# Chunk normalisation in the WKV phase moved from the vector engine to GpSimd, with new waits and a shared helper

A Trainium2 kernel in raw Bass, reviewed for correctness before it was run.

## The reference

~~~python
import numpy as np
import jax
import jax.numpy as jnp
def _softmax(x, axis=-1):
    return jax.nn.softmax(x, axis=axis)
def _gelu(x):
    return jax.nn.gelu(x, approximate=True)
def _silu(x):
    return jax.nn.silu(x)
def _sigmoid(x):
    return jax.nn.sigmoid(x)
def _layernorm(x, axis=-1, eps=1e-05):
    m = jnp.mean(x, axis=axis, keepdims=True)
    v = jnp.var(x, axis=axis, keepdims=True)
    return (x - m) / jnp.sqrt(v + eps)
def _scatter_add(tgt, idx, src, axis=0):
    return tgt.at[idx].add(src)
def _segment_sum(src, seg, n):
    return jax.ops.segment_sum(src, seg, n)
kernel_name = 'mk_seq_preln_d2_jaxref_r8_e67c14'
def setup_inputs(seed: int=0):
    np.random.seed(seed)
    _w = jnp.asarray
    def _L0_attn_setup():
        import jax, jax.numpy as jnp
        import numpy as np
        HEADS, DK, DV = (16, 16, 64)
        EPS = 1e-12
        def l2norm(t):
            n = jnp.linalg.norm(t, axis=-1, keepdims=True)
            return t / jnp.maximum(n, EPS)
        def tanh_norm(t):
            n = jnp.linalg.norm(t, axis=-1, keepdims=True)
            return jnp.tanh(n) * (t / jnp.maximum(n, EPS))
        def split_heads(x, h):
            b, n, hd = x.shape
            return x.reshape(b, n, h, hd // h).transpose(0, 2, 1, 3)
        key = jax.random.key(seed)
        k1, k2, k3, k4 = jax.random.split(key, 4)
        b, n, dim = (2, 256, 128)
        tokens = jax.random.normal(k1, (b, n, dim), dtype=jnp.float32)
        Wq = jax.random.normal(k2, (dim, DK * HEADS), dtype=jnp.float32) * 0.02
        Wkv = jax.random.normal(k3, (dim, (DK + DV) * HEADS), dtype=jnp.float32) * 0.02
        Wout = jax.random.normal(k4, (DV * HEADS, dim), dtype=jnp.float32) * 0.02
        return {'tokens': tokens, 'Wq': Wq, 'Wkv': Wkv, 'Wout': Wout}
    _L0_attn_in = _L0_attn_setup()
    def _L0_ffn_setup():
        import jax, jax.numpy as jnp
        import numpy as np
        DIM = 128
        HIDDEN = 384
        SCALE = 1.0 / 127.0
        def _dequant(w_int, dtype):
            return w_int.astype(dtype) * jnp.asarray(SCALE, dtype)
        key = jax.random.key(seed)
        k_x, k_g, k_u, k_d = jax.random.split(key, 4)
        x = jax.random.normal(k_x, (4, 256, DIM), dtype=jnp.float32)
        w_gate = jax.random.randint(k_g, (HIDDEN, DIM), -127, 128, dtype=jnp.int32)
        w_up = jax.random.randint(k_u, (HIDDEN, DIM), -127, 128, dtype=jnp.int32)
        w_down = jax.random.randint(k_d, (DIM, HIDDEN), -127, 128, dtype=jnp.int32)
        return {'x': x, 'w_gate': w_gate, 'w_up': w_up, 'w_down': w_down}
    _L0_ffn_in = _L0_ffn_setup()
    def _L1_attn_setup():
        import jax, jax.numpy as jnp
        import numpy as np
        import math
        D_MODEL = 128
        LAYER_ID = 6
        NUM_LAYERS = 12
        B, T = (8, 256)
        MIN_P = -1e+38
        def _init_params():
            C = D_MODEL
            r01 = LAYER_ID / (NUM_LAYERS - 1)
            r1a0 = 1.0 - LAYER_ID / NUM_LAYERS
            h = np.arange(C, dtype=np.float32)
            decay_speed = -5.0 + 8.0 * (h / (C - 1)) ** (0.7 + 1.3 * r01)
            zigzag = ((np.arange(C) + 1) % 3 - 1).astype(np.float32) * 0.5
            U = np.float32(math.log(0.3)) + zigzag
            xx = (np.arange(C, dtype=np.float32) / C).reshape(1, 1, C)
            tmk = xx ** r1a0
            tmv = xx ** r1a0 + 0.3 * r01
            tmr = xx ** (0.5 * r1a0)
            return (jnp.asarray(decay_speed), jnp.asarray(U), jnp.asarray(tmk, jnp.float32), jnp.asarray(tmv, jnp.float32), jnp.asarray(tmr, jnp.float32))
        def _wkv(W, U, k, v):
            w = -jnp.exp(W)
            Bb, Tt, Cc = k.shape
            aa0 = jnp.zeros((Bb, Cc), k.dtype)
            bb0 = jnp.zeros((Bb, Cc), k.dtype)
            pp0 = jnp.full((Bb, Cc), MIN_P, k.dtype)
            def step(carry, kv_t):
                aa, bb, pp = carry
                kt, vt = kv_t
                ww = U + kt
                p = jnp.maximum(pp, ww)
                e1 = jnp.exp(pp - p)
                e2 = jnp.exp(ww - p)
                y = (e1 * aa + e2 * vt) / (e1 * bb + e2)
                ww2 = pp + w
                p2 = jnp.maximum(ww2, kt)
                e1b = jnp.exp(ww2 - p2)
                e2b = jnp.exp(kt - p2)
                return ((e1b * aa + e2b * vt, e1b * bb + e2b, p2), y)
            kT = jnp.swapaxes(k, 0, 1)
            vT = jnp.swapaxes(v, 0, 1)
            _, yT = jax.lax.scan(step, (aa0, bb0, pp0), (kT, vT))
            return jnp.swapaxes(yT, 0, 1)
        def _reference_tuple_inner(x, W, U, time_mix_k, time_mix_v, time_mix_r, Wk, Wv, Wr, Wo):
            xs = jnp.pad(x, ((0, 0), (1, 0), (0, 0)))[:, :-1]
            xk = x * time_mix_k + xs * (1.0 - time_mix_k)
            xv = x * time_mix_v + xs * (1.0 - time_mix_v)
            xr = x * time_mix_r + xs * (1.0 - time_mix_r)
            K = jnp.einsum('btc,dc->btd', xk, Wk)
            V = jnp.einsum('btc,dc->btd', xv, Wv)
            R = jnp.einsum('btc,dc->btd', xr, Wr)
            wkv = _wkv(W, U, K, V)
            hidden = jax.lax.stop_gradient(wkv[:, -1, :])
            rwkv = jax.nn.sigmoid(R) * wkv
            output = jnp.einsum('btc,dc->btd', rwkv, Wo)
            return (output, hidden)
        key = jax.random.key(seed)
        k0, k1, k2, k3, k4 = jax.random.split(key, 5)
        W, U, tmk, tmv, tmr = _init_params()
        C = D_MODEL
        s = 1.0 / math.sqrt(C)
        return {'x': jax.random.normal(k0, (B, T, C), jnp.float32), 'W': W, 'U': U, 'time_mix_k': tmk, 'time_mix_v': tmv, 'time_mix_r': tmr, 'Wk': jax.random.normal(k1, (C, C), jnp.float32) * s, 'Wv': jax.random.normal(k2, (C, C), jnp.float32) * s, 'Wr': jax.random.normal(k3, (C, C), jnp.float32) * s, 'Wo': jax.random.normal(k4, (C, C), jnp.float32) * s}
    _L1_attn_in = _L1_attn_setup()
    def _L1_ffn_setup():
        import math
        import jax, jax.numpy as jnp
        import numpy as np
        D_MODEL = 128
        D_HIDDEN = 512
        N_EXPERTS = 8
        TOP_K = 2
        CAPACITY_FACTOR = 1.25
        key = jax.random.key(seed)
        ks = jax.random.split(key, 8)
        s = 0.02
        x = jax.random.normal(ks[0], (4, 256, D_MODEL), dtype=jnp.float32)
        router_w = jax.random.normal(ks[1], (D_MODEL, N_EXPERTS), dtype=jnp.float32) * s
        router_b = jnp.zeros((N_EXPERTS,), dtype=jnp.float32)
        w1 = jax.random.normal(ks[2], (N_EXPERTS, D_MODEL, D_HIDDEN), dtype=jnp.float32) * s
        b1 = jnp.zeros((N_EXPERTS, D_HIDDEN), dtype=jnp.float32)
        w2 = jax.random.normal(ks[3], (N_EXPERTS, D_HIDDEN, D_MODEL), dtype=jnp.float32) * s
        b2 = jnp.zeros((N_EXPERTS, D_MODEL), dtype=jnp.float32)
        return {'x': x, 'router_w': router_w, 'router_b': router_b, 'w1': w1, 'b1': b1, 'w2': w2, 'b2': b2}
    _L1_ffn_in = _L1_ffn_setup()
    _d = {'L0_attn_tokens': _L0_attn_in['tokens'], 'L0_attn_Wq': _L0_attn_in['Wq'], 'L0_attn_Wkv': _L0_attn_in['Wkv'], 'L0_attn_Wout': _L0_attn_in['Wout'], 'L0_ffn_w_gate': _L0_ffn_in['w_gate'], 'L0_ffn_w_up': _L0_ffn_in['w_up'], 'L0_ffn_w_down': _L0_ffn_in['w_down'], 'L1_attn_W': _L1_attn_in['W'], 'L1_attn_U': _L1_attn_in['U'], 'L1_attn_time_mix_k': _L1_attn_in['time_mix_k'], 'L1_attn_time_mix_v': _L1_attn_in['time_mix_v'], 'L1_attn_time_mix_r': _L1_attn_in['time_mix_r'], 'L1_attn_Wk': _L1_attn_in['Wk'], 'L1_attn_Wv': _L1_attn_in['Wv'], 'L1_attn_Wr': _L1_attn_in['Wr'], 'L1_attn_Wo': _L1_attn_in['Wo'], 'L1_ffn_router_w': _L1_ffn_in['router_w'], 'L1_ffn_router_b': _L1_ffn_in['router_b'], 'L1_ffn_w1': _L1_ffn_in['w1'], 'L1_ffn_b1': _L1_ffn_in['b1'], 'L1_ffn_w2': _L1_ffn_in['w2'], 'L1_ffn_b2': _L1_ffn_in['b2']}
    _x0 = _d['L0_attn_tokens']
    _d['L0_attn_tokens'] = jax.random.normal(jax.random.fold_in(jax.random.key(seed), 1), (8, 256, 128), dtype=_x0.dtype)
    del _x0
    return _d
def reference(L0_attn_tokens, L0_attn_Wq, L0_attn_Wkv, L0_attn_Wout, L0_ffn_w_gate, L0_ffn_w_up, L0_ffn_w_down, L1_attn_W, L1_attn_U, L1_attn_time_mix_k, L1_attn_time_mix_v, L1_attn_time_mix_r, L1_attn_Wk, L1_attn_Wv, L1_attn_Wr, L1_attn_Wo, L1_ffn_router_w, L1_ffn_router_b, L1_ffn_w1, L1_ffn_b1, L1_ffn_w2, L1_ffn_b2):
    def _L0_attn_ref(tokens, Wq, Wkv, Wout):
        import jax, jax.numpy as jnp
        import numpy as np
        HEADS, DK, DV = (16, 16, 64)
        EPS = 1e-12
        def l2norm(t):
            n = jnp.linalg.norm(t, axis=-1, keepdims=True)
            return t / jnp.maximum(n, EPS)
        def tanh_norm(t):
            n = jnp.linalg.norm(t, axis=-1, keepdims=True)
            return jnp.tanh(n) * (t / jnp.maximum(n, EPS))
        def split_heads(x, h):
            b, n, hd = x.shape
            return x.reshape(b, n, h, hd // h).transpose(0, 2, 1, 3)
        q = split_heads(tokens @ Wq, HEADS)
        kv = split_heads(tokens @ Wkv, HEADS)
        k, v = (kv[..., :DK], kv[..., DK:])
        q, k, v = (l2norm(q), l2norm(k), l2norm(v))
        sim = jnp.einsum('bhid,bhjd->bhij', q, k)
        attn = jnp.square(jax.nn.relu(sim))
        out = jnp.einsum('bhij,bhjd->bhid', attn, v)
        out = tanh_norm(out)
        b, h, n, d = out.shape
        out = out.transpose(0, 2, 1, 3).reshape(b, n, h * d)
        return out @ Wout
    def _L0_ffn_ref(x, w_gate, w_up, w_down):
        import jax, jax.numpy as jnp
        import numpy as np
        DIM = 128
        HIDDEN = 384
        SCALE = 1.0 / 127.0
        def _dequant(w_int, dtype):
            return w_int.astype(dtype) * jnp.asarray(SCALE, dtype)
        wg = _dequant(w_gate, x.dtype)
        wu = _dequant(w_up, x.dtype)
        wd = _dequant(w_down, x.dtype)
        gate = jnp.einsum('bsd,hd->bsh', x, wg)
        up = jnp.einsum('bsd,hd->bsh', x, wu)
        h = jax.nn.silu(gate) * up
        return jnp.einsum('bsh,dh->bsd', h, wd)
    def _L1_attn_ref(x, W, U, time_mix_k, time_mix_v, time_mix_r, Wk, Wv, Wr, Wo):
        import jax, jax.numpy as jnp
        import numpy as np
        import math
        D_MODEL = 128
        LAYER_ID = 6
        NUM_LAYERS = 12
        B, T = (8, 256)
        MIN_P = -1e+38
        def _init_params():
            C = D_MODEL
            r01 = LAYER_ID / (NUM_LAYERS - 1)
            r1a0 = 1.0 - LAYER_ID / NUM_LAYERS
            h = np.arange(C, dtype=np.float32)
            decay_speed = -5.0 + 8.0 * (h / (C - 1)) ** (0.7 + 1.3 * r01)
            zigzag = ((np.arange(C) + 1) % 3 - 1).astype(np.float32) * 0.5
            U = np.float32(math.log(0.3)) + zigzag
            xx = (np.arange(C, dtype=np.float32) / C).reshape(1, 1, C)
            tmk = xx ** r1a0
            tmv = xx ** r1a0 + 0.3 * r01
            tmr = xx ** (0.5 * r1a0)
            return (jnp.asarray(decay_speed), jnp.asarray(U), jnp.asarray(tmk, jnp.float32), jnp.asarray(tmv, jnp.float32), jnp.asarray(tmr, jnp.float32))
        def _wkv(W, U, k, v):
            w = -jnp.exp(W)
            Bb, Tt, Cc = k.shape
            aa0 = jnp.zeros((Bb, Cc), k.dtype)
            bb0 = jnp.zeros((Bb, Cc), k.dtype)
            pp0 = jnp.full((Bb, Cc), MIN_P, k.dtype)
            def step(carry, kv_t):
                aa, bb, pp = carry
                kt, vt = kv_t
                ww = U + kt
                p = jnp.maximum(pp, ww)
                e1 = jnp.exp(pp - p)
                e2 = jnp.exp(ww - p)
                y = (e1 * aa + e2 * vt) / (e1 * bb + e2)
                ww2 = pp + w
                p2 = jnp.maximum(ww2, kt)
                e1b = jnp.exp(ww2 - p2)
                e2b = jnp.exp(kt - p2)
                return ((e1b * aa + e2b * vt, e1b * bb + e2b, p2), y)
            kT = jnp.swapaxes(k, 0, 1)
            vT = jnp.swapaxes(v, 0, 1)
            _, yT = jax.lax.scan(step, (aa0, bb0, pp0), (kT, vT))
            return jnp.swapaxes(yT, 0, 1)
        def _reference_tuple_inner(x, W, U, time_mix_k, time_mix_v, time_mix_r, Wk, Wv, Wr, Wo):
            xs = jnp.pad(x, ((0, 0), (1, 0), (0, 0)))[:, :-1]
            xk = x * time_mix_k + xs * (1.0 - time_mix_k)
            xv = x * time_mix_v + xs * (1.0 - time_mix_v)
            xr = x * time_mix_r + xs * (1.0 - time_mix_r)
            K = jnp.einsum('btc,dc->btd', xk, Wk)
            V = jnp.einsum('btc,dc->btd', xv, Wv)
            R = jnp.einsum('btc,dc->btd', xr, Wr)
            wkv = _wkv(W, U, K, V)
            hidden = jax.lax.stop_gradient(wkv[:, -1, :])
            rwkv = jax.nn.sigmoid(R) * wkv
            output = jnp.einsum('btc,dc->btd', rwkv, Wo)
            return (output, hidden)
        return _reference_tuple_inner(x, W, U, time_mix_k, time_mix_v, time_mix_r, Wk, Wv, Wr, Wo)[0]
    def _L1_ffn_ref(x, router_w, router_b, w1, b1, w2, b2):
        import math
        import jax, jax.numpy as jnp
        import numpy as np
        D_MODEL = 128
        D_HIDDEN = 512
        N_EXPERTS = 8
        TOP_K = 2
        CAPACITY_FACTOR = 1.25
        B, T, D = x.shape
        N = B * T
        E = N_EXPERTS
        capacity = max(1, math.ceil(N / E * CAPACITY_FACTOR))
        x_flat = x.reshape(N, D)
        logits = x_flat.astype(jnp.float32) @ router_w + router_b
        gates = jax.nn.softmax(logits, axis=-1)
        _, topk_idx = jax.lax.top_k(gates, TOP_K)
        expert_mask = jax.nn.one_hot(topk_idx, E, dtype=jnp.int32).sum(1)
        pos = jnp.cumsum(expert_mask, axis=0) - 1
        expert_mask = expert_mask * (pos < capacity)
        valid = expert_mask > 0
        pos_c = jnp.where(valid, pos, capacity)
        e_idx = jnp.broadcast_to(jnp.arange(E), (N, E))
        dispatched = x_flat[:, None, :] * valid[:, :, None].astype(x.dtype)
        buf = jnp.zeros((E, capacity + 1, D), x.dtype).at[e_idx.ravel(), pos_c.ravel()].add(dispatched.reshape(N * E, D))
        buf = buf[:, :capacity]
        h = jax.nn.gelu(jnp.einsum('ecd,edh->ech', buf, w1) + b1[:, None, :], approximate=False)
        out = jnp.einsum('ech,ehd->ecd', h, w2) + b2[:, None, :]
        pos_g = jnp.minimum(pos_c, capacity - 1)
        gathered = out[e_idx, pos_g]
        weights = (gates * valid).astype(x.dtype)
        y = jnp.einsum('ned,ne->nd', gathered, weights)
        return y.reshape(B, T, D)
    x = L0_attn_tokens
    x = x + _L0_attn_ref(_layernorm(x, axis=-1), L0_attn_Wq, L0_attn_Wkv, L0_attn_Wout)
    x = x + _L0_ffn_ref(_layernorm(x, axis=-1), L0_ffn_w_gate, L0_ffn_w_up, L0_ffn_w_down)
    x = x + _L1_attn_ref(_layernorm(x, axis=-1), L1_attn_W, L1_attn_U, L1_attn_time_mix_k, L1_attn_time_mix_v, L1_attn_time_mix_r, L1_attn_Wk, L1_attn_Wv, L1_attn_Wr, L1_attn_Wo)
    x = x + _L1_ffn_ref(_layernorm(x, axis=-1), L1_ffn_router_w, L1_ffn_router_b, L1_ffn_w1, L1_ffn_b1, L1_ffn_w2, L1_ffn_b2)
    return x
_drawn_inputs = setup_inputs
def setup_inputs(seed=0):
    import zlib
    import numpy as np
    out = dict(_drawn_inputs(seed))
    spreads = {'L1_ffn_router_b': (0.0, 2.0), 'L1_ffn_b1': (0.0, 2.0), 'L1_ffn_b2': (0.0, 2.0)}
    factors = {'L1_attn_W': 8.0,
     'L1_attn_U': 8.0,
     'L1_attn_time_mix_k': 8.0,
     'L1_attn_time_mix_v': 8.0,
     'L1_attn_time_mix_r': 8.0,
     'L1_attn_Wk': 8.0,
     'L1_attn_Wv': 8.0,
     'L1_attn_Wr': 8.0,
     'L1_attn_Wo': 8.0,
     'L1_ffn_router_w': 64.0,
     'L1_ffn_w1': 64.0,
     'L1_ffn_w2': 64.0}
    for name, (base, spread) in spreads.items():
        noise = np.random.default_rng([zlib.crc32(name.encode()), seed]).standard_normal(out[name].shape)
        drawn = base * np.exp(spread * noise) if base else spread * noise
        out[name] = jnp.asarray(drawn.astype(out[name].dtype))
    for name, factor in factors.items():
        out[name] = (out[name] * factor).astype(out[name].dtype)
    return out
~~~

## The kernel before

This version passed the check below.

Parts that the change does not touch are left out, as marked.

~~~python
from contextlib import ExitStack
import concourse.bass as bass
from concourse import mybir
F32 = mybir.dt.float32
BF16 = mybir.dt.bfloat16
I32 = mybir.dt.int32
U32 = mybir.dt.uint32
ALU = mybir.AluOpType
ACT = mybir.ActivationFunctionType
AX = mybir.AxisListType
P = 128
BATCH, T = 8, 256
TOKENS = BATCH * T
TILES = TOKENS // P
TPB = T // P
LN_EPS = 1e-5
HEADS, DK, DV = 16, 16, 64
PAIRS = HEADS // 2
NORM_FLOOR = 1e-24
RSQRT_MAGIC = float(0x5F3759DF)
Q_PART = (0, 0, 1, 1, 0, 2)
K_PART = (0, 1, 0, 1, 2, 0)
COMBOS = len(Q_PART)
# ... lines 24 to 56 left out
def attention_phase(nc, x_in, Wq, Wkv, Wout, ident_in, pick_in, sel_in, parts, x_res, sem_of, load_next, prepare_next, ln_next):
    with ExitStack() as ctx:
        def sb(name, shape, dt=F32):
            return ctx.enter_context(nc.sbuf_tensor("at_" + name, shape, dt))
        def bank(name):
            return ctx.enter_context(nc.psum_tensor("at_" + name, [P, 512], F32))
        sem = sem_of("at")
        QK, V, HQ = 2 * HEADS * DK, HEADS * DV, P // DK
# ... lines 65 to 79 left out
        ln_var = sb("ln_var", [P, TILES])
        xn = sb("xn", [P, TPB, P])
        xnT = [sb(f"xnT{i}", [P, T]) for i in range(2)]
        v_raw = [sb(f"v_raw{i}", [P, TPB, V]) for i in range(2)]
# ... lines 84 to 102 left out
        w_loaded, consts_ready = sem("w_loaded"), sem("consts_ready")
        xn_ready, tx_done, xT_ready = sem("xn_ready"), sem("tx_done"), sem("xT_ready")
        qk_done, sq_ready = sem("qk_done"), sem("sq_ready")
        p1_ready, rest_ready, p2_ready, p3_ready = (
# ... lines 107 to 127 left out
        STACKED = 16 * 2 * COMBOS
# ... lines 129 to 149 left out
        def _(pe):
            mm = nc.tensor.matmul
            def transpose_x(b, bank):
                pe.wait_ge(xn_ready, b.count(1, 1))
                for t in range(TPB):
                    last = nc.tensor.transpose(bank[:, t * P:(t + 1) * P], xn[:, t, :], ident[:, :])
                last.then_inc(tx_done, 1)
            def project_qk(b, s, bank):
                pe.wait_ge(xT_ready, b.count(1, 1))
# ... lines 159 to 337 left out
        def _(act):
# ... lines 339 to 347 left out
            def copy_xT(b, bank):
                act.wait_ge(tx_done, b.count(1, 1))
                act.wait_ge(v_done, b.count(4, -4))
                nc.scalar.copy(xnT[b.par][:, :], bank[:, 0:T]).then_inc(xT_ready, 1)
# ... lines 352 to 449 left out
            copy_fT(At(0, 7), odd)
        @block.vector
        def _(dve):
            v = nc.vector
            def normalize_x(b):
                dve.wait_ge(tx_done, b.count(1))
                for t in range(TPB):
                    at = b.count(TPB, t)
                    last = v.tensor_scalar(xn[:, t, :], x_res[:, bass.ds(at * P, P)],
                                           mv[:, :, :].rearrange("p a c -> p (a c)")[:, bass.ds(at * 2, 1)],
                                           rstd[:, bass.ds(at, 1)], ALU.subtract, ALU.mult)
                last.then_inc(xn_ready, 1)
            def split_rest(b, s, bank):
                at = slice(2 * s, 2 * s + 2)
# ... lines 464 to 580 left out
            def x_stats(first, end, link):
# ... lines 582 to 586 left out
                for t in range(first, end):
                    link.done(v.bn_aggr(mv[:, t, :], stats[:, t, :]))
                link.wait()
                var, r = ln_var[:, first:end], rstd[:, first:end]
                link(v.tensor_scalar(var, mv[:, first:end, 1], LN_EPS, None, ALU.add))
                rsqrt(nc, link, r, var, a[:, first:end], r.bitcast(I32), var.bitcast(I32))
            link = Chain(dve, chain_sems[0])
# ... lines 594 to 632 left out
        @block.gpsimd
        def _(pool):
            g = nc.gpsimd
            pool.wait_ge(w_loaded, 16 * 7)
            g.memset(f_parts[:, :, :], 0.0).then_inc(consts_ready, 1)
            g.tensor_copy(ident16[:, :], ident[:, :]).then_inc(consts_ready, 1)
            g.tensor_copy(sel[:, :, :], sel_f32[:, :, :]).then_inc(consts_ready, 1)
            def scale_v(b, half):
                pool.wait_ge(key_factor_ready, b.count(1, 1))
                for t in range(TPB):
                    heads = v_raw[b.par][:, t, :].rearrange("p (s e d) -> p s e d", e=2, d=DV)[:, 4 * half:4 * half + 4, 1, :]
# ... lines 644 to 646 left out
            def part3(b, s):
                at = slice(2 * s, 2 * s + 2)
                pool.wait_ge(p2_ready, b.count(2, s + 1))
                g.tensor_tensor(part[b.par][2][:, at, :], rest[:, at, :], part[b.par][1][:, at, :],
                                ALU.subtract).then_inc(p3_ready, 1)
            def square(b, s):
                h = 2 * s + 1
                pool.wait_ge(relu_ready, b.count(16, h + 1))
                r = attn[h % 8][:, :, :]
                g.tensor_tensor(r, r, r, ALU.mult).then_inc(attn_odd, 1)
            def square_ob(b, s):
                pool.wait_ge(ob_ready, b.count(8, s + 1))
                o = ob[b.par][:, s, :]
                g.tensor_tensor(osq[b.par][:, s, :], o, o, ALU.mult).then_inc(osq_ready, 1)
# ... lines 661 to 686 left out
            body(b1)
            with pool.Fori(0, 2) as i:
                for c in (2, 3):
                    body(At(i, c))
            body(At(0, 6), qk=False)
            body(At(0, 7), qk=False, v=False)
            prepare_next(pool, nc.gpsimd)
            square_ob(At(0, 7), PAIRS - 2)
            square_ob(At(0, 7), PAIRS - 1)
CHAIN_PER_BODY = (1 + 2 + 2 + 3) + (6 + 1) + 4 + (1 + 2 + 3) + (6 + 1)
CHUNKS = 4
TPC = TILES // CHUNKS
CW = TPC * P
HIDDEN = 384
HB = HIDDEN // P
INT_SCALE = 1.0 / 127.0
def layernorm_stats(nc, link, x_res, t, first, end):
    v = nc.vector
    for a in range(first, end):
        link.done(v.bn_stats(t["stats"][:, a, :], x_res[:, a * P:(a + 1) * P]))
    link.wait()
    for a in range(first, end):
        link.done(v.bn_aggr(t["mv"][:, a, :], t["stats"][:, a, :]))
    link.wait()
    var, rstd = t["var"][:, first:end], t["rstd"][:, first:end]
    link(v.tensor_scalar(var, t["mv"][:, first:end, 1], LN_EPS, None, ALU.add))
    rsqrt(nc, link, rstd, var, t["a"][:, first:end], rstd.bitcast(I32), var.bitcast(I32))
def normalize_chunk(nc, x_res, t, c, xn, ready):
    for a in range(TPC):
        n = c * TPC + a
        last = nc.vector.tensor_scalar(xn[:, a, 0:P], x_res[:, n * P:(n + 1) * P], t["mv"][:, n, 0:1],
                                       t["rstd"][:, n:n + 1], ALU.subtract, ALU.mult)
    last.then_inc(ready, 1)
def ln_tiles(sb):
    return {"stats": sb("ln_stats", [P, TILES, 6]), "mv": sb("ln_mv", [P, TILES, 2]), "var": sb("ln_var2", [P, TILES]),
            "rstd": sb("ln_rstd", [P, TILES]), "a": sb("ln_a", [P, TILES])}
class FfnInputs:
    def __init__(self, ctx, nc):
        self.w_int = ctx.enter_context(nc.sbuf_tensor("ff_w_int", [P, 3, HIDDEN], I32))
        self.w_gu = ctx.enter_context(nc.sbuf_tensor("ff_w_gu", [P, 2, HIDDEN], F32))
        self.w_dn = ctx.enter_context(nc.sbuf_tensor("ff_w_dn", [P, HB, P], F32))
        self.ident = ctx.enter_context(nc.sbuf_tensor("ff_ident", [P, P], F32))
        self.loaded, self.w_ready = (ctx.enter_context(nc.semaphore(n)) for n in ("ff_loaded", "ff_w_ready"))
    def load(self, sp, w_gate_t, w_up_t, w_down_t, ident_in):
        sp.dma_start(self.w_int[:, 0, :], w_gate_t).then_inc(self.loaded, 16)
        sp.dma_start(self.w_int[:, 1, :], w_up_t).then_inc(self.loaded, 16)
        sp.dma_start(self.w_int[:, 2, :].rearrange("p (k d) -> p k d", k=HB),
                     w_down_t.rearrange("(k p) d -> p k d", p=P)).then_inc(self.loaded, 16)
        sp.dma_start(self.ident[:, :], ident_in).then_inc(self.loaded, 16)
    def dequantise(self, pool, g):
        pool.wait_ge(self.loaded, 64)
        g.tensor_scalar(self.w_gu[:, :, :], self.w_int[:, 0:2, :], INT_SCALE, None, ALU.mult).then_inc(self.w_ready, 1)
        g.tensor_scalar(self.w_dn[:, :, :].rearrange("p k d -> p (k d)"), self.w_int[:, 2, :], INT_SCALE, None,
                        ALU.mult).then_inc(self.w_ready, 1)
def ffn_phase(nc, inputs, x_res, ln, ln_next, sem_of, load_next, clear_next):
    with ExitStack() as ctx:
        def sb(name, shape, dt=F32):
            return ctx.enter_context(nc.sbuf_tensor("ff_" + name, shape, dt))
        def bank(name):
            return ctx.enter_context(nc.psum_tensor("ff_" + name, [P, 512], F32))
        sem = sem_of("ff")
        ident, w_gu, w_dn, w_ready = inputs.ident, inputs.w_gu, inputs.w_dn, inputs.w_ready
        xn = [sb(f"xn{i}", [P, TPC, P]) for i in range(2)]
        xnT = [sb(f"xnT{i}", [P, CW]) for i in range(2)]
        silu = [sb(f"silu{i}", [P, CW]) for i in range(2)]
# ... lines 752 to 755 left out
        y_bank = bank("y")
        xn_ready, tx_done, xT_ready = sem("xn_ready"), sem("tx_done"), sem("xT_ready")
        gate_done, up_done, silu_ready, h_ready = sem("gate_done"), sem("up_done"), sem("silu_ready"), sem("h_ready")
        down_done, x_ready = sem("down_done"), sem("x_ready")
        chain = [sem(f"chain{i}") for i in range(3)]
        block = ctx.enter_context(nc.Block())
        @block.sync
        def _(sp):
            load_next(sp)
        @block.gpsimd
        def _(pool):
            clear_next(nc.gpsimd)
        @block.tensor
        def _(pe):
            mm = nc.tensor.matmul
            def transpose_x(c):
                pe.wait_ge(xn_ready, c.count(1, 1))
                pe.wait_ge(xT_ready, c.count(1))
                for a in range(TPC):
                    last = nc.tensor.transpose(xt_bank[:, a * P:(a + 1) * P], xn[c.par][:, a, :], ident[:, :])
                last.then_inc(tx_done, 1)
            def gate_and_up(c, k, first=False):
                n = (c.par * HB + k) % 2
                if not first:
                    pe.wait_ge(h_ready, c.count(HB, k - 1))
                mm(g_bank[n][:, :], w_gu[:, 0, k * P:(k + 1) * P], xnT[c.par][:, :], start=True, stop=True).then_inc(gate_done, 1)
# ... lines 782 to 790 left out
            def body(c, first=False, last=False):
                gate_and_up(c, 1, first)
                if not last:
                    transpose_x(c + 1)
                gate_and_up(c, 2)
                if not last:
                    pe.wait_ge(xT_ready, (c + 1).count(1, 1))
                    gate_and_up(c + 1, 0)
# ... lines 799 to 808 left out
        def _(act):
            def copy_xT(c):
                act.wait_ge(tx_done, c.count(1, 1))
                nc.scalar.copy(xnT[c.par][:, :], xt_bank[:, :]).then_inc(xT_ready, 1)
            def body(c, first=False, last=False):
                for k in range(HB):
                    n = (c.par * HB + k) % 2
                    act.wait_ge(gate_done, c.count(HB, k + 1))
                    if not (first and k < 2):
                        act.wait_ge(h_ready, c.count(HB, k - 1))
                    nc.scalar.activation(silu[n][:, :], g_bank[n][:, :], ACT.Silu).then_inc(silu_ready, 1)
                    if k == 1 and not last:
                        copy_xT(c + 1)
            copy_xT(At(0, 0))
            body(At(0, 0), first=True)
            for c in (1, 2):
                body(At(0, c))
            body(At(0, 3), last=True)
        @block.vector
        def _(dve):
            v = nc.vector
            def next_stats(c, link):
                dve.wait_ge(x_ready, c + 1)
                layernorm_stats(nc, link, x_res, ln_next, c * TPC, (c + 1) * TPC)
            def body(c, link, first=False, last=False):
                if not last:
                    normalize_chunk(nc, x_res, ln, c.c + 1, xn[(c + 1).par], xn_ready)
                for k in range(HB):
                    n = (c.par * HB + k) % 2
                    dve.wait_ge(silu_ready, c.count(HB, k + 1))
                    dve.wait_ge(up_done, c.count(HB, k + 1))
                    v.tensor_tensor(h[c.par][:, k, :], silu[n][:, :], u_bank[n][:, :], ALU.mult).then_inc(h_ready, 1)
                if c.c:
                    next_stats(c.c - 1, link)
                dve.wait_ge(down_done, c.count(1, 1))
                x = x_res[:, bass.ds(c.count(CW), CW)]
                v.tensor_tensor(x, x, y_bank[:, :], ALU.add).then_inc(x_ready, 1)
            link = Chain(dve, chain[0])
            normalize_chunk(nc, x_res, ln, 0, xn[0], xn_ready)
            layernorm_stats(nc, link, x_res, ln, TILES - TPC, TILES)
            body(At(0, 0), link, first=True)
            link = Chain(dve, chain[1])
            for c in (1, 2):
                body(At(0, c), link)
            link = Chain(dve, chain[2])
            body(At(0, 3), link, last=True)
MIN_P = -1e38
RECIPROCAL_MAGIC = float(0x7EF311C3)
MIX = ("k", "v", "r")
class WkvInputs:
    def __init__(self, ctx, nc):
        def sb(name, shape):
            return ctx.enter_context(nc.sbuf_tensor("wk_" + name, shape, F32))
        self.w = {m: sb("w_" + m, [P, P]) for m in ("k", "v", "r", "o")}
        self.ident = sb("ident", [P, P])
        self.cols = sb("cols", [P, 5])
        self.loaded = ctx.enter_context(nc.semaphore("wk_loaded"))
    def load(self, sp, W, U, mixes, weights_t, ident_in):
        for n, col in enumerate((W, U, *mixes)):
            sp.dma_start(self.cols[:, n:n + 1], col).then_inc(self.loaded, 16)
        for m, src in zip(("k", "v", "r", "o"), weights_t):
            sp.dma_start(self.w[m][:, :], src).then_inc(self.loaded, 16)
        sp.dma_start(self.ident[:, :], ident_in).then_inc(self.loaded, 16)
def wkv_phase(nc, inputs, x_res, ln, ln_next, sem_of):
    with ExitStack() as ctx:
        def sb(name, shape, dt=F32):
            return ctx.enter_context(nc.sbuf_tensor("wk_" + name, shape, dt))
        def bank(name):
            return ctx.enter_context(nc.psum_tensor("wk_" + name, [P, 512], F32))
        sem = sem_of("wk")
        NB = CW // T
        w, ident, cols, w_loaded = inputs.w, inputs.ident, inputs.cols, inputs.loaded
        decay = sb("decay", [P, 2])
        keep = sb("keep", [P, 3])
        xn = [sb(f"xn{i}", [P, TPC, P]) for i in range(2)]
        xT = [sb(f"xT{i}", [P, NB, T + 1]) for i in range(2)]
        mixed = {m: sb("mixed_" + m, [P, NB, T]) for m in MIX}
        kept = {m: sb("kept_" + m, [P, NB, T]) for m in MIX}
        V = sb("V", [P, NB, T])
        R = [sb(f"R{i}", [P, NB, T]) for i in range(2)]
# ... lines 889 to 897 left out
        y_bank = [bank(f"y{i}") for i in range(2)]
        consts, xn_ready, tx_done, xT_ready = (
            sem("consts"), sem("xn_ready"), sem("tx_done"), sem("xT_ready"))
        kept_ready, mixed_ready, proj_done, k_used, v_copied, er_ready = (
            sem("kept_ready"), sem("mixed_ready"), sem("proj_done"), sem("k_used"), sem("v_copied"), sem("er_ready"))
        d_ready, relu_ready, e_ready, sums_ready = sem("d_ready"), sem("relu_ready"), sem("e_ready"), sem("sums_ready")
        den_ready, inv_ready = sem("den_ready"), sem("inv_ready")
        rw_ready, out_done, x_ready, decay_ready = sem("rw_ready"), sem("out_done"), sem("x_ready"), sem("decay_ready")
        chain, pool_chain = sem("chain"), sem("pool_chain")
        block = ctx.enter_context(nc.Block())
        @block.gpsimd
        def _(pool):
# ... lines 910 to 913 left out
            for i in range(2):
                g.memset(xT[i][:, :, 0:1], 0.0).then_inc(consts, 1)
            pool.wait_ge(w_loaded, 160)
            g.tensor_scalar(keep[:, :], cols[:, 2:5], -1.0, 1.0, ALU.mult, ALU.add).then_inc(consts, 1)
            pool.wait_ge(decay_ready, 1)
            g.tensor_scalar(decay[:, 1:2], decay[:, 0:1], -1.0, None, ALU.mult).then_inc(consts, 1)
            def invert(c):
                x, y, a = (t[:, :, :] for t in (den[c.par], inv_den[c.par], newton))
                pool.wait_ge(den_ready, c.count(1, 1))
                pool.wait_ge(rw_ready, c.count(1, -1))
                link(g.tensor_scalar(y.bitcast(I32), x.bitcast(I32), -1.0, RECIPROCAL_MAGIC, ALU.mult, ALU.add))
                for n in range(3):
                    link(g.tensor_tensor(a, x, y, ALU.mult))
                    link(g.tensor_scalar(a, a, -1.0, 2.0, ALU.mult, ALU.add))
                    done = g.tensor_tensor(y, a, y, ALU.mult)
                    if n < 2:
                        link(done)
                done.then_inc(inv_ready, 1)
            link = Chain(pool, pool_chain)
            for c in range(CHUNKS - 1):
                invert(At(0, c))
        @block.tensor
        def _(pe):
            mm = nc.tensor.matmul
            def transpose_x(c):
                pe.wait_ge(xn_ready, c.count(1, 1))
                pe.wait_ge(xT_ready, c.count(1))
                for a in range(TPC):
                    last = nc.tensor.transpose(xt_bank[:, a * P:(a + 1) * P], xn[c.par][:, a, :], ident[:, :])
                last.then_inc(tx_done, 1)
            def project(c):
                for n, (m, dst) in enumerate((("k", k_bank), ("v", v_bank), ("r", r_bank))):
                    pe.wait_ge(mixed_ready, c.count(3, n + 1))
                    if m == "k":
                        pe.wait_ge(d_ready, c.count(3))
                    if m == "v":
# ... lines 950 to 963 left out
            project(At(0, 0))
            for c in range(CHUNKS):
                if c < CHUNKS - 1:
                    transpose_x(At(0, c + 1))
                if c < CHUNKS - 1:
                    project(At(0, c + 1))
                if c:
                    output(At(0, c - 1))
            output(At(0, CHUNKS - 1))
        @block.scalar
        def _(act):
            def copy_xT(c):
                act.wait_ge(tx_done, c.count(1, 1))
                nc.scalar.copy(xT[c.par][:, :, 1:T + 1], xt_bank[:, :].rearrange("p (b t) -> p b t", b=NB)).then_inc(xT_ready, 1)
            def keep_last(c):
# ... lines 979 to 986 left out
            def body(c, last=False):
# ... lines 988 to 997 left out
                for n, (dst, src) in enumerate((("e1", "d1"), ("e2", "d2"))):
                    act.wait_ge(relu_ready, c.count(2, n + 1))
                    exp(c, e[dst], e[src], -1.0)
                if not last:
                    copy_xT(c + 1)
                    keep_last(c + 1)
# ... lines 1004 to 1014 left out
            body(At(0, 3), last=True)
        @block.vector
        def _(dve):
            v = nc.vector
            def mix(c):
                for n, m in enumerate(MIX):
# ... lines 1021 to 1042 left out
            def residual(c):
                dve.wait_ge(out_done, c.count(1, 1))
                x = x_res[:, bass.ds(c.count(CW), CW)]
                v.tensor_tensor(x, x, y_bank[c.par][:, :], ALU.add).then_inc(x_ready, 1)
            def body(c, link, last=False):
                K = k_bank[:, :].rearrange("p (b t) -> p b t", b=NB)
                now, nxt = pp[:, :, 0:T], pp[:, :, 1:T + 1]
                dve.wait_ge(proj_done, c.count(3, 1))
                for b in range(NB):
                    link.done(v.tensor_tensor_scan(pp[:, b, 1:T + 1], decay[:, 1:2].to_broadcast([P, T]), K[:, b, :],
                                                   MIN_P, ALU.add, ALU.max))
                link.wait()
                v.scalar_tensor_tensor(e["g1"][:, :, :], now, decay[:, 1:2], nxt, ALU.add, ALU.subtract).then_inc(d_ready, 1)
                v.tensor_tensor(e["g2"][:, :, :], K, nxt, ALU.subtract).then_inc(d_ready, 1)
                v.scalar_tensor_tensor(e["t2"][:, :, :], K, cols[:, 1:2], now, ALU.add, ALU.subtract).then_inc(d_ready, 1)
                if not last:
                    normalize_chunk(nc, x_res, ln, c.c + 1, xn[(c + 1).par], xn_ready)
                if c.c > 1:
                    residual(c + -2)
                dve.wait_ge(d_ready, c.count(3, 3))
                dve.wait_ge(e_ready, c.count(4, 2))
                dve.wait_ge(v_copied, c.count(1, 1))
                link(v.tensor_tensor(e["ev"][:, :, :], e["e2b"][:, :, :], V[:, :, :], ALU.mult))
                for src, dst in (("ev", aa), ("e2b", bb)):
                    for b in range(NB):
                        done = v.tensor_tensor_scan(dst[:, b, 1:T + 1], e["e1b"][:, b, :], e[src][:, b, :],
                                                    0.0, ALU.mult, ALU.add)
                        if b < NB - 1:
                            link.done(done)
                    done.then_inc(sums_ready, 1)
                if not last:
                    mix(c + 1)
                total(c, link)
                if last:
                    dve.wait_ge(den_ready, c.count(1, 1))
                    link(v.reciprocal(inv_den[c.par][:, :, :], den[c.par][:, :, :]))
                if c.c:
                    finish_chunk(c + -1, link)
            link = Chain(dve, chain)
            normalize_chunk(nc, x_res, ln, 0, xn[0], xn_ready)
            layernorm_stats(nc, link, x_res, ln, TILES - TPC, TILES)
            mix(At(0, 0))
            dve.wait_ge(consts, 7)
            for c in range(CHUNKS):
                body(At(0, c), link, last=c == CHUNKS - 1)
            finish(At(0, CHUNKS - 1), link)
            dve.wait_ge(x_ready, CHUNKS - 2)
            layernorm_stats(nc, link, x_res, ln_next, 0, 2 * TPC)
            residual(At(0, CHUNKS - 2))
            residual(At(0, CHUNKS - 1))
EXPERTS, EXPERT_HIDDEN, CAPACITY = 8, 512, 320
SLOTS = EXPERTS * CAPACITY
KB = EXPERT_HIDDEN // P
SLOT_TILES = ((0, 128), (128, 128), (256, 64))
GROUP = 4
GROUPS = SLOTS // P // GROUP
ROW = P + 2 * EXPERTS
FAR = 1e6
def moe_consts(np):
    tokens = np.arange(TILES, dtype=np.float32) * P + np.arange(P, dtype=np.float32)[:, None]
    return {
        "iota": np.tile(np.arange(EXPERTS, dtype=np.float32), (P, 1)),
# ... lines 1105 to 1107 left out
class MoeInputs:
    def __init__(self, ctx, nc):
        def sb(name, shape):
            return ctx.enter_context(nc.sbuf_tensor("mo_" + name, shape, F32))
# ... lines 1112 to 1118 left out
        self.slots = nc.dram_tensor("mo_slots", [SLOTS, ROW], F32).ap()
        self.answers = nc.dram_tensor("mo_answers", [2 * TOKENS, P], F32).ap()
        self.blank_ready, self.emptied, self.zeroed = (
            ctx.enter_context(nc.semaphore("mo_" + n)) for n in ("blank_ready", "emptied", "zeroed"))
        self.consts_loaded, *self.w1_loaded = (ctx.enter_context(nc.semaphore(n)) for n in ("mo_consts", "mo_w1_0", "mo_w1_1"))
        self.w2_loaded = [ctx.enter_context(nc.semaphore(f"mo_w2_{i}")) for i in range(2)]
# ... lines 1125 to 1151 left out
def moe_phase(nc, inputs, a, out, x_res, ln, sem_of):
    with ExitStack() as ctx:
        def sb(name, shape, dt=F32):
            return ctx.enter_context(nc.sbuf_tensor("mo_" + name, shape, dt))
        def bank(name):
            return ctx.enter_context(nc.psum_tensor("mo_" + name, [P, 512], F32))
        sem = sem_of("mo")
        slots, answers, emptied, zeroed = inputs.slots, inputs.answers, inputs.emptied, inputs.zeroed
        SPP = SLOTS // P
# ... lines 1161 to 1166 left out
        b1 = sb("b1", [P, EXPERTS * KB])
        rows = sb("rows", [P, TILES, ROW])
        xT = [sb(f"xT{i}", [P, CW]) for i in range(2)]
        wide = lambda n, dt=F32: sb(n, [P, TPC, EXPERTS], dt)
# ... lines 1171 to 1186 left out
        consts_ready = sem("consts_ready")
        xn_ready, tx_done, xT_ready, logits_done = sem("xn_ready"), sem("tx_done"), sem("xT_ready"), sem("logits_done")
        shifted, exp_ready, mask_ready, counts_done = sem("shifted"), sem("exp_ready"), sem("mask_ready"), sem("counts_done")
        b1_done, b1_ready = sem("b1_done"), sem("b1_ready")
# ... lines 1191 to 1195 left out
        ye_out = [sem(f"ye_out{i}") for i in range(2)]
        got_loaded = [sem(f"got_loaded{c}") for c in range(CHUNKS)]
        y_ready, stored = sem("y_ready"), sem("stored")
        chain = sem("chain")
        CONSTS = 16 * 8
        block = ctx.enter_context(nc.Block())
        out_tiles = out.rearrange("(a p) d -> p a d", p=P)
        @block.sync
        def _(sp):
# ... lines 1205 to 1219 left out
            for i in range(2):
                sp.wait_ge(ye_out[i], 16 * 3 * (EXPERTS // 2))
            for c in range(CHUNKS):
                for k in range(2):
                    at = k * TOKENS + c * CW
                    sp.dma_start(got[:, k, c * TPC:(c + 1) * TPC, :],
                                 answers[at:at + CW, :].rearrange("(a p) d -> p a d", p=P)).then_inc(got_loaded[c], 16)
        @block.gpsimd
        def _(pool):
            g = nc.gpsimd
            g.memset(ones[:, :], 1.0).then_inc(consts_ready, 1)
            pool.wait_ge(consts_loaded, CONSTS)
            g.tensor_copy(tri[:, :], tri32[:, :]).then_inc(consts_ready, 1)
            g.tensor_scalar(far_iota[:, :], iota[:, :], float(EXPERTS), None, ALU.add).then_inc(consts_ready, 1)
            g.tensor_scalar(slot_base[:, :], iota[:, :], float(CAPACITY), -1.0, ALU.mult, ALU.add).then_inc(consts_ready, 1)
            pool.wait_ge(emptied, 16)
            for t in range(TILES):
                if t % TPC == 0:
                    pool.wait_ge(routed, 2 * (t // TPC + 1))
                for k in range(2):
                    g.indirect_dma_start(slots, bass.IndirectOffsetOnAxis(put[k][:, t:t + 1], 0), rows[:, t, :], None,
                                         bounds_check=SLOTS - 1, oob_is_err=False).then_inc(scattered, 16)
            pool.wait_ge(zeroed, 32)
            for e in range(EXPERTS):
                pool.wait_ge(ye_ready, e + 1)
                for n, (_, r) in enumerate(SLOT_TILES):
                    g.indirect_dma_start(answers, bass.IndirectOffsetOnAxis(to[0:r, 3 * e + n:3 * e + n + 1], 0), ye[e % 2][0:r, n, :],
                                         None, bounds_check=2 * TOKENS - 1, oob_is_err=False).then_inc(ye_out[e % 2], 16)
        @block.tensor
        def _(pe):
            mm = nc.tensor.matmul
            N = TPC * EXPERTS
            def route(c):
                pe.wait_ge(xn_ready, c + 1)
                pe.wait_ge(xT_ready, c)
                for n in range(TPC):
                    last = nc.tensor.transpose(xt_bank[:, n * P:(n + 1) * P], rows[:, c * TPC + n, 0:P], ident[:, :])
                last.then_inc(tx_done, 1)
                pe.wait_ge(xT_ready, c + 1)
                for n in range(TPC):
# ... lines 1260 to 1275 left out
            pe.wait_ge(consts_ready, 4)
            for c in range(CHUNKS):
                if c < CHUNKS - 1:
                    pe.wait_ge(shifted, c + 1)
                    route(c + 1)
# ... lines 1281 to 1303 left out
            def body(e, last=False):
                if not last:
                    up(e + 1)
                down(e)
            pe.wait_ge(b1_ready, 1)
            pe.wait_ge(routed, 2 * CHUNKS)
            for g in range(GROUPS):
                if g == 1:
# ... lines 1312 to 1323 left out
        def _(act):
            def copy_xT(c):
                act.wait_ge(tx_done, c + 1)
                nc.scalar.copy(xT[c % 2][:, :], xt_bank[:, :]).then_inc(xT_ready, 1)
            copy_xT(0)
            for c in range(CHUNKS):
                act.wait_ge(shifted, c + 1)
                nc.scalar.activation(logits[:, :, :], logits[:, :, :], ACT.Exp).then_inc(exp_ready, 1)
                if c < CHUNKS - 1:
                    copy_xT(c + 1)
            act.wait_ge(b1_done, 1)
# ... lines 1335 to 1344 left out
                nc.scalar.copy(xeT[:, g * GROUP * P:(g + 1) * GROUP * P], slot_banks[g % 2][:, :]).then_inc(xeT_ready, 1)
            gelu(At(0, 0))
            gelu(At(0, 1))
            with act.Fori(0, 3) as i:
                for c in (2, 3):
                    gelu(At(i, c))
            for c in range(CHUNKS):
                act.wait_ge(y_ready, c + 1)
                act.dma_start(out_tiles[:, c * TPC:(c + 1) * TPC, :],
                              x_res[:, c * CW:(c + 1) * CW].rearrange("p (a d) -> p a d", a=TPC)).then_inc(stored, 16)
            act.wait_ge(stored, 16 * CHUNKS)
        @block.vector
        def _(dve):
            v = nc.vector
            link = Chain(dve, chain)
            normalize_chunk(nc, x_res, ln, 0, rows[:, 0:TPC, :], xn_ready)
            layernorm_stats(nc, link, x_res, ln, 2 * TPC, TILES)
            shape = [P, TPC, EXPERTS]
            each = lambda t: t[:, :].unsqueeze(1).to_broadcast(shape)
            every = lambda t: t.unsqueeze(2).to_broadcast(shape)
            full = lambda t: t[:, :, :]
            tt = v.tensor_tensor
            def shift(c):
                dve.wait_ge(logits_done, c + 1)
                link(tt(full(logits), route_bank[:, 0:TPC * EXPERTS].rearrange("p (t e) -> p t e", e=EXPERTS), each(rb), ALU.add))
                link(v.reduce_max(top[:, :], full(logits), AX.X))
                tt(full(logits), full(logits), every(top[:, :]), ALU.subtract).then_inc(shifted, 1)
            def choose(c):
                dve.wait_ge(exp_ready, c + 1)
                gates = rows[:, c * TPC:(c + 1) * TPC, P:P + EXPERTS]
                link(v.reduce_sum(denom[:, :], full(logits), AX.X))
                link(v.reciprocal(denom[:, :], denom[:, :]))
# ... lines 1377 to 1386 left out
                tt(mask[:, c * TPC:(c + 1) * TPC, :], full(hot[0]), full(hot[1]), ALU.add).then_inc(mask_ready, 1)
                link(v.scalar_tensor_tensor(rows[:, c * TPC:(c + 1) * TPC, P + EXPERTS:ROW], full(hot[1]), float(TOKENS),
                                            every(tokens[:, c * TPC:(c + 1) * TPC]), ALU.mult, ALU.add))
            def place(c):
                dve.wait_ge(counts_done, c + 1)
                places = y_bank[0][:, 0:TPC * EXPERTS].rearrange("p (t e) -> p t e", e=EXPERTS)
                link.done(v.tensor_scalar(full(over), places, float(CAPACITY), FAR, ALU.is_gt, ALU.mult))
                link(tt(full(slot), places, each(slot_base), ALU.add))
                link(tt(full(slot), full(slot), full(over), ALU.add))
                for k in range(2):
                    link(tt(full(prod), full(hot[k]), full(slot), ALU.mult))
                    link(v.reduce_sum(top[:, :], full(prod), AX.X))
                    v.tensor_copy(put[k][:, c * TPC:(c + 1) * TPC], top[:, :]).then_inc(routed, 1)
                    dve.wait_ge(routed, 2 * c + k + 1)
            dve.wait_ge(consts_ready, 4)
            for c in range(CHUNKS):
                shift(c)
                if c < CHUNKS - 1:
                    normalize_chunk(nc, x_res, ln, c + 1, rows[:, (c + 1) * TPC:(c + 2) * TPC, :], xn_ready)
                choose(c)
                place(c)
            dve.wait_ge(meta_loaded, 16 * 3)
            for e in range(EXPERTS):
                for q, dst in ((0, gate), (EXPERTS, to)):
                    for r, cols in ((P, slice(0, 2)), (64, slice(2, 3))):
                        last = v.tensor_copy(dst[0:r, 3 * e + cols.start:3 * e + cols.stop], meta[0:r, e, cols, q + e])
                last.then_inc(meta_read, 1)
            def body(e):
                dve.wait_ge(down_done, e.count(1, 1))
                dve.wait_ge(ye_out[e.par], e.half(48))
                bias = b2[:, bass.ds(e.count(P), P)]
                for n, (_, r) in enumerate(SLOT_TILES):
                    done = v.tensor_tensor(ye[e.par][0:r, n, :], y_bank[e.par][0:r, n * P:(n + 1) * P], bias[0:r, :], ALU.add)
                done.then_inc(y_read, 1)
# ... lines 1421 to 1427 left out
            with dve.Fori(0, 3) as i:
                for c in (2, 3):
                    body(At(i, c))
            for c in range(CHUNKS):
                dve.wait_ge(got_loaded[c], 32)
                x = x_res[:, c * CW:(c + 1) * CW]
# ... lines 1434 to 1449 left out
def two_layer_program(nc, a, out):
    with ExitStack() as ctx:
        def sem_of(phase):
            return lambda name: ctx.enter_context(nc.semaphore(f"{phase}_{name}"))
        x_res = ctx.enter_context(nc.sbuf_tensor("x_res", [P, TILES * P], F32))
        parts = nc.dram_tensor("parts", [2, 3, 2 * HEADS * DK, T], BF16).ap()
# ... lines 1456 to 1458 left out
        ln_ffn, ln_wkv, ln_moe = (ln_tiles(lambda name, shape: ctx.enter_context(nc.sbuf_tensor(name + phase, shape, F32)))
# ... lines 1460 to 1473 left out
def kernel(**inputs):
# ... lines 1475 to 1488 left out
    args = {name: nc.dram_tensor("in_" + name, a.shape, mybir.dt.from_np(a.dtype), kind="ExternalInput").ap()
            for name, a in arrays.items()}
    out = nc.dram_tensor("out", [BATCH, T, P], F32, kind="ExternalOutput").ap()
# ... lines 1492 to 1494 left out
~~~

## The change

The WKV phase is loaded on the vector engine, so the layer-norm normalisation of chunks 1 to 3 is handed to GpSimd, which had little to do between reciprocals. `normalize_chunk` now takes the engine as an argument, and GpSimd runs it ahead of the inversions. It waits on `tx_done` before it reuses an `xn` buffer, and on the vector chain reaching `STATS_STEPS` before it uses the statistics of the last chunk. Chunk 0 stays on the vector engine, so the first transposes start as early as before.

~~~diff
--- before.py
+++ after.py
@@ -710,12 +710,12 @@
     link.wait()
     var, rstd = t["var"][:, first:end], t["rstd"][:, first:end]
     link(v.tensor_scalar(var, t["mv"][:, first:end, 1], LN_EPS, None, ALU.add))
     rsqrt(nc, link, rstd, var, t["a"][:, first:end], rstd.bitcast(I32), var.bitcast(I32))
-def normalize_chunk(nc, x_res, t, c, xn, ready):
+def normalize_chunk(engine, x_res, t, c, xn, ready):
     for a in range(TPC):
         n = c * TPC + a
-        last = nc.vector.tensor_scalar(xn[:, a, 0:P], x_res[:, n * P:(n + 1) * P], t["mv"][:, n, 0:1],
+        last = engine.tensor_scalar(xn[:, a, 0:P], x_res[:, n * P:(n + 1) * P], t["mv"][:, n, 0:1],
                                        t["rstd"][:, n:n + 1], ALU.subtract, ALU.mult)
     last.then_inc(ready, 1)
 def ln_tiles(sb):
     return {"stats": sb("ln_stats", [P, TILES, 6]), "mv": sb("ln_mv", [P, TILES, 2]), "var": sb("ln_var2", [P, TILES]),
@@ -831,9 +831,9 @@
                 dve.wait_ge(x_ready, c + 1)
                 layernorm_stats(nc, link, x_res, ln_next, c * TPC, (c + 1) * TPC)
             def body(c, link, first=False, last=False):
                 if not last:
-                    normalize_chunk(nc, x_res, ln, c.c + 1, xn[(c + 1).par], xn_ready)
+                    normalize_chunk(v, x_res, ln, c.c + 1, xn[(c + 1).par], xn_ready)
                 for k in range(HB):
                     n = (c.par * HB + k) % 2
                     dve.wait_ge(silu_ready, c.count(HB, k + 1))
                     dve.wait_ge(up_done, c.count(HB, k + 1))
@@ -843,17 +843,18 @@
                 dve.wait_ge(down_done, c.count(1, 1))
                 x = x_res[:, bass.ds(c.count(CW), CW)]
                 v.tensor_tensor(x, x, y_bank[:, :], ALU.add).then_inc(x_ready, 1)
             link = Chain(dve, chain[0])
-            normalize_chunk(nc, x_res, ln, 0, xn[0], xn_ready)
+            normalize_chunk(v, x_res, ln, 0, xn[0], xn_ready)
             layernorm_stats(nc, link, x_res, ln, TILES - TPC, TILES)
             body(At(0, 0), link, first=True)
             link = Chain(dve, chain[1])
             for c in (1, 2):
                 body(At(0, c), link)
             link = Chain(dve, chain[2])
             body(At(0, 3), link, last=True)
 MIN_P = -1e38
+STATS_STEPS = 2 * TPC + 1 + 2 + 3 * 3
 RECIPROCAL_MAGIC = float(0x7EF311C3)
 MIX = ("k", "v", "r")
 class WkvInputs:
     def __init__(self, ctx, nc):
@@ -929,10 +930,17 @@
                     if n < 2:
                         link(done)
                 done.then_inc(inv_ready, 1)
             link = Chain(pool, pool_chain)
-            for c in range(CHUNKS - 1):
-                invert(At(0, c))
+            for c in range(1, CHUNKS):
+                if c > 1:
+                    pool.wait_ge(tx_done, c - 1)
+                if c == CHUNKS - 1:
+                    pool.wait_ge(chain, STATS_STEPS)
+                normalize_chunk(g, x_res, ln, c, xn[c % 2], xn_ready)
+                if c > 1:
+                    invert(At(0, c - 2))
+            invert(At(0, CHUNKS - 2))
         @block.tensor
         def _(pe):
             mm = nc.tensor.matmul
             def transpose_x(c):
@@ -1054,10 +1062,8 @@
                 link.wait()
                 v.scalar_tensor_tensor(e["g1"][:, :, :], now, decay[:, 1:2], nxt, ALU.add, ALU.subtract).then_inc(d_ready, 1)
                 v.tensor_tensor(e["g2"][:, :, :], K, nxt, ALU.subtract).then_inc(d_ready, 1)
                 v.scalar_tensor_tensor(e["t2"][:, :, :], K, cols[:, 1:2], now, ALU.add, ALU.subtract).then_inc(d_ready, 1)
-                if not last:
-                    normalize_chunk(nc, x_res, ln, c.c + 1, xn[(c + 1).par], xn_ready)
                 if c.c > 1:
                     residual(c + -2)
                 dve.wait_ge(d_ready, c.count(3, 3))
                 dve.wait_ge(e_ready, c.count(4, 2))
@@ -1078,10 +1084,11 @@
                     link(v.reciprocal(inv_den[c.par][:, :, :], den[c.par][:, :, :]))
                 if c.c:
                     finish_chunk(c + -1, link)
             link = Chain(dve, chain)
-            normalize_chunk(nc, x_res, ln, 0, xn[0], xn_ready)
+            normalize_chunk(v, x_res, ln, 0, xn[0], xn_ready)
             layernorm_stats(nc, link, x_res, ln, TILES - TPC, TILES)
+            assert link.n == STATS_STEPS, link.n
             mix(At(0, 0))
             dve.wait_ge(consts, 7)
             for c in range(CHUNKS):
                 body(At(0, c), link, last=c == CHUNKS - 1)
@@ -1356,9 +1363,9 @@
         @block.vector
         def _(dve):
             v = nc.vector
             link = Chain(dve, chain)
-            normalize_chunk(nc, x_res, ln, 0, rows[:, 0:TPC, :], xn_ready)
+            normalize_chunk(v, x_res, ln, 0, rows[:, 0:TPC, :], xn_ready)
             layernorm_stats(nc, link, x_res, ln, 2 * TPC, TILES)
             shape = [P, TPC, EXPERTS]
             each = lambda t: t[:, :].unsqueeze(1).to_broadcast(shape)
             every = lambda t: t.unsqueeze(2).to_broadcast(shape)
@@ -1401,9 +1408,9 @@
             dve.wait_ge(consts_ready, 4)
             for c in range(CHUNKS):
                 shift(c)
                 if c < CHUNKS - 1:
-                    normalize_chunk(nc, x_res, ln, c + 1, rows[:, (c + 1) * TPC:(c + 2) * TPC, :], xn_ready)
+                    normalize_chunk(v, x_res, ln, c + 1, rows[:, (c + 1) * TPC:(c + 2) * TPC, :], xn_ready)
                 choose(c)
                 place(c)
             dve.wait_ge(meta_loaded, 16 * 3)
             for e in range(EXPERTS):
~~~

## The check

The check is the build for the chip, then a run in the instruction-level simulator with its race detector on. The run must end, and the outputs must be finite and agree with the reference within bounds. The ways it can end:

A. it passes
B. a data race: two accesses to the same memory (SBUF, PSUM or DRAM) that nothing orders, a PSUM bank conflict among them
C. a semaphore race: a wait that different increments can meet, or an increment or clear that is not ordered with a wait and can change what the wait sees
D. deadlock or hang: instructions wait on each other for ever, whether the build finds the cycle, the simulator stops, or the run times out
E. NaN or inf turns up in an output or on the way
F. wrong values: finite, but they differ from the reference by more than the check allows
G. a read of memory that was never written or still holds another tile's data, or an access out of bounds
H. the build refuses the kernel: no space, an operand or instruction that the hardware rules do not allow, or a check of the builder such as low-precision accumulation
I. the chip stops the program with an error

## The review, before the run

**`xn_ready` (least trusted).** The semaphore used to have one incrementing engine, and now it has two. The vector engine adds 1 for chunk 0 with `normalize_chunk(v, x_res, ln, 0, xn[0], xn_ready)`. GpSimd adds 1 for each of chunks 1 to 3. The tensor engine only counts: `pe.wait_ge(xn_ready, c.count(1, 1))`, so `transpose_x(0)` waits for 1.

For that wait to mean "chunk 0 is written", GpSimd's first increment must come after the vector engine's. For c = 1 both new guards are skipped (`if c > 1`, `if c == CHUNKS - 1`). Earlier on GpSimd come memsets, `pool.wait_ge(w_loaded, 160)` and `pool.wait_ge(decay_ready, 1)`. The first is a set of weight loads.

The second appears to come from ScalarE's exponential of W, which needs only `cols`. Neither passes through the vector engine, unless the omitted ScalarE prologue issues that exponential after `copy_xT(At(0, 0))`. In that case `tx_done` would supply the order. The exponential has no input from the transposes, so the natural place is before the copy.

If it is before, the count can reach 1 from chunk 1 alone. The tensor engine would then transpose `xn[0]` while the vector engine still writes it. `tx_done` would rise and let GpSimd write chunk 2 into that same `xn[0]`. Timing probably hides this: four small vector operations against several GpSimd constants and an activation. A race detector judges ordering, not timing.

**`xn` reuse.** Chunk 2 writes `xn[0]` after `tx_done >= 1`, and chunk 3 writes `xn[1]` after `tx_done >= 2`. These are the right transposes, provided the first count is sound.

**Statistics.** Chunks 1 and 2 were finished in the FFN phase by `next_stats`, before the block boundary that all the reused memory already relies on. Chunk 3 is written at the start of this phase, and GpSimd waits on `chain`, which only the vector engine increments. The count is 4 + 4 + 1 + 2 + 9 = 20 = `STATS_STEPS`. The body of `rsqrt` is not shown, but the build-time assert on `link.n` covers a miscount. Vector writes to `mv` columns 12 to 15 do not overlap GpSimd's earlier reads.

**`x_res`.** `residual(1)` writes chunk 1 after `out_done`, which follows transpose 1 and hence GpSimd's read of that chunk. The same chain holds for chunks 2 and 3. Safe.

**Deadlock.** GpSimd's order is normalise 1, normalise 2, invert 0, normalise 3, invert 1, invert 2. Invert 0 needs `den_ready` 1 from `total(0)`, which follows `mix(1)`. That needs transpose 1, hence normalise 1. Nothing before `total(0)` needs chunk 3.

Invert 1 needs `total(1)`, after `mix(2)`, which needs normalise 2. Invert 2 needs `total(2)`, after `mix(3)`, which needs normalise 3, and also `rw_ready >= 1` from the vector body of chunk 1, which of the inversions needs only invert 0. There is no cycle.

**Legality and numerics.** All operands are in SBUF, so the rule that GpSimd cannot reach PSUM is kept. The operation is fp32 subtract then multiply with two fp32 `[P, 1]` scalars. All call sites pass an engine object. The formula is unchanged, and the FFN and MoE calls still run on the vector engine.

**Verdict.** The uncovered point is the first GpSimd increment of `xn_ready`. No visible line orders it after the vector engine's, and waiting for `tx_done >= 1` or `xn_ready >= 1` at c = 1 would close it. A separate semaphore for GpSimd's chunks would also do.

A 23%, B 10%, C 57%, D 2%, E 1%, F 1%, G 2%, H 3%, I 1%.

Forecast: C

## The result

The version failed with a semaphore race.

~~~text
SemaphoreRace: Pool (I-4211) increments semaphore 173:wk_xn_ready from 1 to 2 and is not ordered after PE (I-4290)'s wait for it >= 1, which can be met by DVE (I-4491) (incremented it to 1) and also by this update: on hardware the wait may pass after either.
~~~

## The repair

A later version passed the same check. Against the failing version:

~~~diff
--- before.py
+++ after.py
@@ -926,20 +926,19 @@
                 for n in range(3):
                     link(g.tensor_tensor(a, x, y, ALU.mult))
                     link(g.tensor_scalar(a, a, -1.0, 2.0, ALU.mult, ALU.add))
                     done = g.tensor_tensor(y, a, y, ALU.mult)
                     if n < 2:
                         link(done)
                 done.then_inc(inv_ready, 1)
             link = Chain(pool, pool_chain)
             for c in range(1, CHUNKS):
-                if c > 1:
-                    pool.wait_ge(tx_done, c - 1)
+                pool.wait_ge(tx_done, max(c - 1, 1))
                 if c == CHUNKS - 1:
                     pool.wait_ge(chain, STATS_STEPS)
                 normalize_chunk(g, x_res, ln, c, xn[c % 2], xn_ready)
                 if c > 1:
                     invert(At(0, c - 2))
             invert(At(0, CHUNKS - 2))
         @block.tensor
         def _(pe):
             mm = nc.tensor.matmul
~~~

## Why

**The cause.** Before the change, only the vector engine incremented `xn_ready`, once per chunk, so a count of c + 1 meant that chunks 0 to c were written. The change splits the increments:

- The vector engine keeps `normalize_chunk(v, x_res, ln, 0, xn[0], xn_ready)`, which adds 1.
- GpSimd runs `normalize_chunk(g, x_res, ln, c, xn[c % 2], xn_ready)` for c = 1, 2, 3, which adds 3.

The tensor engine still reads the number alone, with `pe.wait_ge(xn_ready, c.count(1, 1))`. For chunk 0 that is a wait for 1. A count of 1 names the vector engine's increment only if GpSimd cannot add its own first.

**The missing order.** In GpSimd's first trip, c = 1, `if c > 1:` skips the wait on `tx_done`, and `if c == CHUNKS - 1:` skips the wait on `chain`. Earlier in that stream, the visible waits are on `w_loaded` and `decay_ready`. Neither is shown to follow the chunk-0 normalisation or its transposes.

**The message by count.** The vector engine "incremented it to 1". The next increment, "from 1 to 2", is therefore GpSimd's first, for chunk 1. The tensor engine's wait for `>= 1` is the chunk-0 wait, the only one with that threshold. GpSimd's increment is not ordered after that wait, so either increment could satisfy it. In the reported run the vector engine came first, so the objection is to the order not being guaranteed.

The report also settles a point in the omitted ScalarE code. If `decay_ready` followed `copy_xT(At(0, 0))`, the increment would have been ordered after the wait through `tx_done`. It was not.

**The repair.** `pool.wait_ge(tx_done, max(c - 1, 1))` replaces the guarded wait. The thresholds for c = 1, 2, 3 become 1, 1, 2. For c = 2 and c = 3 nothing changes, so the only effective difference is the new wait for 1 at c = 1.

The first `tx_done` increment hangs on the last chunk-0 transpose, which follows the tensor engine's wait on `xn_ready`, which now only the vector engine can meet. GpSimd's first increment therefore comes after both. This is a cure: chunk 0 is written and transposed before GpSimd counts at all. The cost is that GpSimd cannot start normalising chunk 1 before the chunk-0 transposes are done.

**Later counts.** All later increments come from GpSimd in program order. Its chunk-2 increment may still precede the tensor engine's wait for 2. That is harmless, because its chunk-1 increment comes earlier in the same stream, and the repaired version passed.

**Unrelated lines.** `STATS_STEPS`, its assert, the wait on `chain`, the engine argument of `normalize_chunk`, and the FFN and MoE calls are unchanged by the repair.

**Not settled.** No run shows GpSimd actually overtaking the vector engine. Separate semaphores for the two engines would also remove the ambiguity (not run).

## On a chip

It could do harm: if GpSimd's increment arrived first, the tensor engine could transpose an `xn[0]` that the vector engine had not finished writing, and chunk 0 could come out wrong. This rests on the code and on the Trainium skill's architecture page ("Trainium Architecture — The Big Picture"), by which engines run independent streams ordered only by semaphores. Nothing shown says how often that order would occur; GpSimd has extra constants and a wait on `decay_ready` before its work, so it has more to do before its first increment than the vector engine has.

## The review in hindsight

The review forecast the right letter and the right place. The deciding step was to ask, for `xn_ready`, not whether the total was still four but which engine could supply the first increment. It then walked GpSimd's trip c = 1 and found both guards skipped. It kept apart what timing would hide and what a race detector judges, and the tool's "from 1 to 2" bears that out.

It also flagged the unseen code that bears on this, the place of the exponential in ScalarE's prologue, and said how that would change the answer.

One suggested fix is less certain than it was put. The review offered "`tx_done >= 1` or `xn_ready >= 1`" as equal cures. The first is the repair that passed. The second orders GpSimd's increment after the vector engine's, which protects the data, but not after the tensor engine's wait. Whether the checker would accept it is not run. The accepted repair does leave GpSimd's chunk-2 increment unordered with the wait for 2, so it may, though there the competing increments come from one engine.

## What to carry to other kernels

When work that increments a counting semaphore moves to another engine, list every engine that now increments it. For each threshold, ask which increments could reach it first; an unchanged total does not show that. Examine the first trip separately, because guards such as `if c > 1` that are right for buffer reuse can skip the only wait that would order the two sources. Check whether the second source waits for something the consumer does after its own wait; that is what ordered the increments here.
